# A change to a kernel

A Trainium2 kernel in Tile for eight cores. Each change is traced through the code before it is run; then its result is given, and at the end why.

## The inputs

From the reference program:

~~~python
kernel_name = 'mk_conv_seq_d2_conv_nchw128_r2_b4e403'
~~~

The reference program's inputs, by name, type and shape, before any split over the cores:

~~~text
x: bfloat16 [16, 64, 64, 64]
L0_conv_w1: bfloat16 [64, 64, 3, 3]
L0_conv_b1: bfloat16 [64]
L0_conv_w2: bfloat16 [64, 64, 3, 3]
L0_conv_b2: bfloat16 [64]
L1_conv_qkv_w: bfloat16 [192, 64]
L1_conv_o1_w: bfloat16 [64, 64]
L1_conv_o2_w: bfloat16 [64, 64]
L1_conv_kln_w: bfloat16 [8, 1, 8]
L1_conv_kln_b: bfloat16 [8, 1, 8]
L1_conv_vln_w: bfloat16 [8, 1, 8]
L1_conv_vln_b: bfloat16 [8, 1, 8]
~~~

## The kernel

This version passes the check below.

~~~python
import numpy as np
from concourse import mybir, bass
from concourse.masks import make_identity
from concourse.libnrt import PhysicalAddress, get_dma_mask_from_physical, logical_to_physical_core_id
ACTF = mybir.ActivationFunctionType
ALU = mybir.AluOpType
AX = mybir.AxisListType
BF = mybir.dt.bfloat16
F32 = mybir.dt.float32
ENG = mybir.EngineType
def input_shard_spec():
    return {"x": (("core_a", "core_b", "hbm"), None, None, None)}
def kernel(tc, ins, outs):
    nc = tc.nc
    out = outs[0]
    x = ins["x"]
    N = 4096
    idx = np.arange(128)
    eye = np.eye(128, dtype=np.float32)
    same = (idx[:, None] // 8 == idx[None, :] // 8).astype(np.float32)
    hm = (idx[:, None] % 64 // 8 == np.arange(8)[None, :]).astype(np.float32)
    gones = (idx[:, None] // 8 == np.arange(16)[None, :]).astype(np.float32)
    half = (idx[:, None] // 64 == idx[None, :] // 64).astype(np.float32)
    mats = nc.inline_tensor(np.concatenate([eye - same / 8.0, gones, half], axis=1).astype(np.float32))
    msk = nc.inline_tensor(np.concatenate([same[:, :64] / N, same[:, :64], hm], axis=1).astype(np.float32))
    with (
        tc.sbuf_pool(name="sb", bufs=1) as sb,
        tc.sbuf_pool(name="wk", bufs=2) as wk,
        tc.psum_pool(name="pp", bufs=1) as pp,
    ):
        zz = sb.tile([128, 512], BF, name="zz")
        nc.vector.memset(zz[:], 0.0)
        xs = [sb.tile([128, 34, 64], BF, name=f"xs{i}") for i in range(2)]
        nc.gpsimd.dma_start(out=xs[0][64:128, 0:18, :], in_=x[0][:, 31:49, :])
        ident = sb.tile([128, 128], BF, name="ident")
        make_identity(nc, ident[:])
        ident = ident[:]
        wn = sb.tile([128, 576], BF, name="wn")
        nc.sync.dma_start(out=wn[0:64, :], in_=ins["L0_conv_w1"].rearrange("o i a b -> o (i a b)"))
        nc.scalar.dma_start(out=wn[64:128, :], in_=ins["L0_conv_w2"].rearrange("o i a b -> o (i a b)"))
        nc.sync.dma_start(out=xs[0][0:64, 1:18, :], in_=x[0][:, 0:17, :])
        nc.sync.dma_start(out=xs[0][0:64, 18:34, :], in_=x[0][:, 17:33, :])
        nc.scalar.dma_start(out=xs[0][64:128, 18:33, :], in_=x[0][:, 49:64, :])
        nc.sync.dma_start(out=xs[1][0:64, 1:34, :], in_=x[1][:, 0:33, :])
        nc.sync.dma_start(out=xs[1][64:128, 0:33, :], in_=x[1][:, 31:64, :])
        warm = sb.tile([128, 1], F32, name="warm")
        nc.scalar.activation(warm[:], zz[:, 0:1], ACTF.Sqrt)
        bias_h = sb.tile([128, 2], BF, name="bias_h")
        for h in range(2):
            for j in range(2):
                nc.gpsimd.dma_start(out=bias_h[64 * h:64 * h + 64, j:j + 1], in_=ins[f"L0_conv_b{j + 1}"].rearrange("(a b) -> a b", b=1))
        mat = sb.tile([128, 272], BF, name="mat")
        nc.gpsimd.dma_start(out=mat[:], in_=mats[:])
        mk = sb.tile([128, 136], F32, name="mk")
        nc.gpsimd.dma_start(out=mk[:], in_=msk[:])
        qkvw = ins["L1_conv_qkv_w"].rearrange("(h t d) i -> t h d i", t=3, d=8)
        wvk = sb.tile([128, 2, 64], BF, name="wvk")
        lm = sb.tile([128, 2, 64], BF, name="lm")
        on2 = sb.tile([64, 2, 64], BF, name="on2")
        nc.gpsimd.dma_start(out=wvk[0:64, 0, :], in_=qkvw[2])
        nc.gpsimd.dma_start(out=wvk[64:128, 0, :], in_=qkvw[1])
        nc.gpsimd.dma_start(out=lm[0:64, 0, :], in_=ins["L1_conv_o1_w"][:, :])
        nc.gpsimd.dma_start(out=lm[64:128, 0, :], in_=qkvw[0])
        nc.gpsimd.dma_start(out=on2[:, 0, :], in_=ins["L1_conv_o2_w"][:, :])
        kb = sb.tile([64, 2, 64], BF, name="kb")
        for j, n in enumerate(("L1_conv_kln_w", "L1_conv_kln_b")):
            src = ins[n].rearrange("h a d -> a (h d)").broadcast_to((64, 64))
            nc.gpsimd.dma_start(out=kb[:, j, :], in_=src)
        colh = sb.tile([128, 2], BF, name="colh")
        for j, s in enumerate(("w", "b")):
            nc.gpsimd.dma_start(out=colh[0:64, j:j + 1], in_=ins[f"L1_conv_vln_{s}"].rearrange("h a d -> (h d) a"))
            nc.gpsimd.dma_start(out=colh[64:128, j:j + 1], in_=ins[f"L1_conv_kln_{s}"].rearrange("h a d -> (h d) a"))
        XT = [sb.tile([128, 34, 66], BF, name=f"XT{i}") for i in range(2)]
        T = [sb.tile([128, 66, 34], BF, name=f"T{i}") for i in range(2)]
        XF = [sb.tile([128, 32, 64], BF, name=f"XF{i}") for i in range(2)]
        OA = [sb.tile([128, 32, 64], BF, name=f"OA{i}") for i in range(2)]
        stage = [sb.tile([128, 8, 2048], BF, name=f"stage{i}") for i in range(2)]
        for i in range(2):
            nc.vector.memset(xs[i][0:64, 0:1, :], 0.0)
            nc.vector.memset(xs[i][64:128, 33:34, :], 0.0)
            for j in (0, 65):
                nc.vector.memset(XT[i][:, :, j:j + 1], 0.0)
                nc.vector.memset(T[i][:, j:j + 1, :], 0.0)
            nc.vector.memset(T[i][0:64, :, 0:1], 0.0)
            nc.vector.memset(T[i][64:128, :, 33:34], 0.0)
        MT = [sb.tile([128, 128], BF, name=f"MT{i}") for i in range(2)]
        o2bd = sb.tile([128, 128], BF, name="o2bd")
        nc.gpsimd.memset(o2bd[:], 0.0)
        rh = [sb.tile([128, 64], BF, name=f"rh{i}") for i in range(2)]
        centre_t = mat[:, 0:128]
        gones_t = mat[:, 128:144]
        half_t = mat[:, 144:272]
        W1 = sb.tile([128, 9, 64], BF, name="W1")
        W2 = sb.tile([128, 9, 64], BF, name="W2")
        bias = sb.tile([128, 2], F32, name="bias")
        nc.vector.tensor_copy(bias[:, 0:1], bias_h[:, 0:1])
        nc.vector.tensor_scalar(bias[:, 1:2], bias_h[:, 1:2], 1.0 / 3.0, None, op0=ALU.mult)
        def one(tag, shape, dt=F32):
            return pp.tile([128, *shape], dt, name=f"p{tag}", tag=f"p{tag}")
        def pair(n, shape):
            return [one(f"{n}{h}", shape) for h in "ab"]
        def small(n, shape, dt=F32):
            return one(f"s{n}", shape, dt)
        def spin(t, n):
            for _ in range(n):
                nc.tensor.matmul(t[:], zz[:, 0:128], zz[:], start=True, stop=True)
        def weights():
            pz = one("2a", [512])
            spin(pz, 6)
            for n, a, b in ((0, 0, 5), (1, 5, 9)):
                pw = small(n, [8, 128], BF)
                for t in range(a, b):
                    for c in range(2):
                        nc.tensor.transpose(pw[64 * c:64 * c + 64, t - a, :], wn[:, t:t + 568:9], ident)
                nc.scalar.copy(W1[:, a:b, :], pw[:, 0:b - a, 0:64])
                nc.vector.tensor_scalar(W2[:, a:b, :], pw[:, 0:b - a, 64:128], 1.0 / 3.0, None, op0=ALU.mult)
            nc.vector.tensor_copy(XT[1][:, :, 1:65], xs[1][:])
            for t in (wvk, lm, on2):
                nc.gpsimd.tensor_copy(t[:, 1, :], t[:, 0, :])
        nc.vector.tensor_copy(XT[0][:, 0:18, 1:65], xs[0][:, 0:18, :])
        nc.vector.tensor_copy(XT[0][:, 18:34, 1:65], xs[0][:, 18:34, :])
        b1 = bias[:, 0:1]
        b2 = bias[:, 1:2]
        TAPS = (3, 4, 5, 6, 7, 8, 0, 1, 2)
        def conv1(i, row, rows, n, mid=None):
            ps = pair(n, [16, 32])
            for k, t in enumerate(TAPS):
                if mid and k == 6:
                    mid()
                dy, dx = divmod(t, 3)
                for r in range(2):
                    for c in range(2):
                        nc.tensor.matmul(
                            ps[r][64 * c:64 * c + 64, 0:rows, :],
                            W1[64 * r:64 * r + 64, t, :],
                            XT[i][64 * r:64 * r + 64, row + dy:row + dy + rows, 32 * c + dx:32 * c + dx + 32],
                            start=(k == 0), stop=(k == 8),
                        )
            return lambda: conv1_out(i, row, rows, ps)
        def conv1_out(i, row, rows, ps):
            for r in range(2):
                lo = 32 * r + row + 1
                for o, s, cs, ci, co in (
                    (0, 0, 128, slice(0, 32), slice(1, 33)),
                    (0, 64, 64, slice(0, 1), slice(33, 34)),
                    (64, 0, 64, slice(31, 32), slice(0, 1)),
                ):
                    dst = T[i][o:o + cs, lo:lo + rows, co]
                    src = ps[r][s:s + cs, 0:rows, ci]
                    if r == 0:
                        nc.scalar.activation(dst, src, ACTF.Relu, bias=b1[s:s + cs], scale=1.0)
                    else:
                        nc.vector.tensor_scalar(dst, src, b1[s:s + cs], 0.0, op0=ALU.add, op1=ALU.max)
        def conv2_mm(i, n, row, rows, res, mid=None):
            ps = pair(n, [16, 32])
            if res:
                for r in range(2):
                    for c in range(2):
                        nc.tensor.matmul(ps[r][64 * c:64 * c + 64, 0:rows, :], ident[:, 64 * c:64 * c + 64], XT[i][:, row + 1:row + 1 + rows, 32 * r + 1:32 * r + 33], start=True, stop=False)
            for k, t in enumerate(TAPS):
                dy, dx = divmod(t, 3)
                if mid and k in mid:
                    mid[k]()
                for r in range(2):
                    for c in range(2):
                        lo = 32 * c + row + dy
                        nc.tensor.matmul(
                            ps[r][64 * c:64 * c + 64, 0:rows, :],
                            W2[64 * r:64 * r + 64, t, :],
                            T[i][64 * r:64 * r + 64, lo:lo + rows, dx:dx + 32],
                            start=(k == 0 and not res), stop=(k == 8),
                        )
            return ps
        def conv2(i, row, rows, n):
            conv2_out(i, row, rows, conv2_mm(i, n, row, rows, False))
        def conv2_out(i, row, rows, ps, res=False):
            lo = row + 1
            for r in range(2):
                xv = XT[i][:, lo:lo + rows, 32 * r + 1:32 * r + 33]
                if res:
                    nc.scalar.activation(xv, ps[r][:, 0:rows, :], ACTF.Identity, bias=b2, scale=1.0)
                    continue
                nc.vector.scalar_tensor_tensor(out=xv, in0=ps[r][:, 0:rows, :], scalar=b2, in1=xv, op0=ALU.add, op1=ALU.add)
            if row == 0:
                nc.vector.tensor_copy(XT[i][0:64, 33, 1:65], XT[i][64:128, 1, 1:65])
            if row + rows == 32:
                nc.vector.tensor_copy(XT[i][64:128, 0, 1:65], XT[i][0:64, 32, 1:65])
        def conv_last(i, n, row, rows, res=False):
            conv_last_out(i, row, rows, conv2_mm(i, n, row, rows, res), res)
        def conv_last_out(i, row, rows, ps, res=False):
            for r in range(2):
                dst = XF[i][:, row:row + rows, 32 * r:32 * r + 32]
                src = ps[r][:, 0:rows, :]
                if not res:
                    xv = XT[i][:, row + 1:row + 1 + rows, 32 * r + 1:32 * r + 33]
                    nc.vector.scalar_tensor_tensor(out=xv, in0=src, scalar=b2, in1=xv, op0=ALU.add, op1=ALU.add)
                    nc.vector.tensor_scalar(dst, xv, 0.0, None, op0=ALU.max)
                elif r == 0 or res == 2:
                    nc.scalar.activation(dst, src, ACTF.Relu, bias=b2, scale=1.0)
                else:
                    nc.vector.tensor_scalar(dst, src, b2, 0.0, op0=ALU.add, op1=ALU.max)
        def piece(i, conv, row, rows, n):
            if conv == 5:
                conv_last(i, n, row, rows)
            elif conv % 2 == 0:
                conv1(i, row, rows, n)()
            else:
                conv2(i, row, rows, n)
        def conv_round(i, rnd, n):
            conv, k = divmod(rnd, 2)
            piece(i, conv, 16 * k, 16, n)
        WVK = sb.tile([128, 128], BF, name="WVK")
        O1T = sb.tile([128, 64], BF, name="O1T")
        WQT = sb.tile([128, 64], BF, name="WQT")
        QB = sb.tile([128, 64], BF, name="QB")
        KD = sb.tile([128, 64], BF, name="KD")
        GT = sb.tile([128, 64], BF, name="GT")
        XQ = sb.tile([128, 2048], BF, name="XQ")
        Q = sb.tile([128, 64], F32, name="Q")
        WW = sb.tile([64, 64], F32, name="WW")
        BK = sb.tile([64, 64], BF, name="BK")
        rhc = sb.tile([128, 64], BF, name="rhc")
        col = sb.tile([128, 3], F32, name="col")
        bvm = sb.tile([64, 64], BF, name="bvm")
        def l1_setup(part):
            if part == 0:
                p = small(0, [128])
                nc.tensor.matmul(p[:], wvk[:].rearrange("p a b -> p (a b)"), centre_t, start=True, stop=True)
                nc.scalar.copy(WVK[:], p[:])
                p = small(1, [64])
                nc.tensor.matmul(p[:], on2[:].rearrange("p a b -> p (a b)"), ident[0:64, 0:64], start=True, stop=True)
                nc.scalar.copy(o2bd[0:64, 0:64], p[0:64, :])
                nc.scalar.copy(o2bd[64:128, 64:128], p[64:128, :])
            elif part == 1:
                p = small(0, [64])
                lmf = lm[:].rearrange("p a b -> p (a b)")
                nc.tensor.matmul(p[:], lmf[0:64], ident[0:64, 0:64], start=True, stop=True)
                nc.scalar.copy(O1T[:], p[:])
                nc.gpsimd.tensor_copy(QB[0:64, :], O1T[0:64, :])
                p = small(1, [64])
                nc.tensor.matmul(p[:], lmf[64:128], ident[64:128, 64:128], start=True, stop=True)
                nc.scalar.copy(WQT[:], p[:])
                nc.gpsimd.tensor_copy(col[:, 0:2], colh[:])
                nc.gpsimd.tensor_scalar(col[:, 2:3], col[:, 0:1], 1.0 / N, None, op0=ALU.mult)
                for j, dst in ((0, WW), (1, BK)):
                    nc.gpsimd.tensor_tensor(dst[:], kb[:, j, :], mk[0:64, 0:64], op=ALU.mult)
                    nc.gpsimd.tensor_scalar(dst[:], dst[:], col[0:64, 0:1], None, op0=ALU.mult)
                nc.gpsimd.tensor_scalar(bvm[:], mk[0:64, 64:128], col[0:64, 1:2], None, op0=ALU.mult)
                nc.gpsimd.tensor_copy(rhc[0:64, :], ident[0:64, 0:64])
            else:
                p = small(1, [64])
                nc.tensor.matmul(p[64:128, :], bvm[:], O1T[0:64, :], start=True, stop=True)
                nc.scalar.copy(Q[64:128, :], p[64:128, :])
                nc.gpsimd.tensor_copy(QB[64:128, :], Q[64:128, :])
                nc.gpsimd.tensor_scalar(KD[64:128, :], ident[64:128, 64:128], col[64:128, 1:2], None, op0=ALU.mult)
                nc.gpsimd.tensor_scalar(rhc[64:128, :], Q[64:128, :], col[64:128, 1:2], None, op0=ALU.mult)
        S, SQ, PK, SD, RR = {}, {}, {}, {}, {}
        def xchunk(i, q):
            return XF[i][:, 8 * q:8 * q + 8, :].rearrange("p a b -> p (a b)")
        def kv_cm(i, q, n, defer=False):
            xf = xchunk(i, q)
            cm = [one(t, [512]) for t in n] if isinstance(n, tuple) else pair(n, [512])
            for h in range(2):
                for c in range(2):
                    nc.tensor.matmul(cm[h][64 * c:64 * c + 64], WVK[64 * h:64 * h + 64, 64 * c:64 * c + 64], xf[64 * h:64 * h + 64, :], start=True, stop=True)
            sq = [wk.tile([128, 512], BF, name="sq", tag="sq", bufs=6) for _ in range(2)]
            SQ[i, q] = sq
            def square(h):
                nc.scalar.activation(sq[h][:], cm[h][:], ACTF.Square)
            if defer:
                return square
            square(0)
            square(1)
        def kv_pk(i, q, n, dve=(0, 0)):
            xf = xchunk(i, q)
            pk = pair(n, [4, 128])
            for s in range(4):
                for h in range(2):
                    for c in range(2):
                        m = 2 * s + c
                        nc.tensor.matmul(pk[h][64 * c:64 * c + 64, s, :], xf[64 * h:64 * h + 64, 64 * m:64 * m + 64], WVK[64 * h:64 * h + 64, :], start=True, stop=True)
            st = S[i, q]
            PK[i, q] = pk
            for h in range(2):
                if dve is None:
                    continue
                if dve[h]:
                    nc.vector.tensor_copy(st[:, 4 * h:4 * h + 4, 0:64], pk[h][:, :, 0:64])
                else:
                    nc.scalar.copy(st[:, 4 * h:4 * h + 4, 0:64], pk[h][:, :, 0:64])
        def kv_tok(i, q, n):
            xf = xchunk(i, q)
            pk = [one(t, [4, 128]) for t in n] if isinstance(n, tuple) else pair(n, [4, 128])
            for s in range(4):
                for h in range(2):
                    for c in range(2):
                        m = 2 * s + c
                        nc.tensor.matmul(pk[h][64 * c:64 * c + 64, s, :], xf[64 * h:64 * h + 64, 64 * m:64 * m + 64], WVK[64 * h:64 * h + 64, :], start=True, stop=True)
            st = wk.tile([128, 8, 144], BF, name="st", tag="st", bufs=4)
            S[i, q] = st
            sqt = wk.tile([128, 128, 8], BF, name="sqt", tag="sqt", bufs=2)
            for h in range(2):
                nc.scalar.activation(sqt[:, 64 * h:64 * h + 64, :].rearrange("p a d -> p (a d)"), pk[h][:].rearrange("p a b -> p (a b)"), ACTF.Square)
            a1 = wk.tile([128, 128, 4], F32, name="a1", tag="a1", bufs=2)
            nc.gpsimd.tensor_tensor(a1[:], sqt[:, :, 0:4], sqt[:, :, 4:8], op=ALU.add)
            a2 = wk.tile([128, 128, 2], F32, name="a2", tag="a2", bufs=2)
            nc.gpsimd.tensor_tensor(a2[:], a1[:, :, 0:2], a1[:, :, 2:4], op=ALU.add)
            ssq = wk.tile([128, 8, 16], F32, name="ssq", tag="ssq", bufs=2)
            nc.gpsimd.tensor_tensor(ssq[:].rearrange("p a (b o) -> p (a b) o", o=1), a2[:, :, 0:1], a2[:, :, 1:2], op=ALU.add)
            PK[i, q] = pk
            SQ[i, q] = ssq
        def tok_copy(i, q, dve=False):
            for h in range(2):
                cp = nc.vector.tensor_copy if dve and h else nc.scalar.copy
                cp(S[i, q][:, 4 * h:4 * h + 4, 0:128], PK[i, q][h][:])
        def tok_norm(i, q, defer=False):
            return kv_norm(i, q, S[i, q], SQ[i, q][:], None, defer)
        def kv_ss(i, q, n, eng=None, defer=False):
            eng = eng or nc.vector
            ssp = small(n, [8, 16])
            for h in range(2):
                for s in range(4):
                    nc.tensor.matmul(ssp[:, 4 * h + s, :], SQ[i, q][h][:, 128 * s:128 * s + 128], gones_t, start=True, stop=True)
            st = wk.tile([128, 8, 144], BF, name="st", tag="st", bufs=4)
            S[i, q] = st
            return kv_norm(i, q, st, ssp[:], eng, defer)
        def v_copy(i, q):
            for h in range(2):
                nc.scalar.copy(S[i, q][:, 4 * h:4 * h + 4, 0:64], PK[i, q][h][:, :, 0:64])
        def kv_norm(i, q, st, ss, eng=None, defer=False):
            eng = eng or nc.vector
            sd = wk.tile([128, 8, 16], F32, name="sd", tag="sd", bufs=3)
            SD[i] = sd
            nc.scalar.activation(sd[:], ss, ACTF.Sqrt, scale=1.0 / 7.0)
            sde = wk.tile([128, 8, 16], F32, name="sde", tag="sde", bufs=3)
            eng.tensor_scalar(sde[:], sd[:], 1e-5, None, op0=ALU.add)
            pr = wk.tile([128, 8, 8], F32, name="pr", tag="pr", bufs=3)
            eng.tensor_tensor(pr[:], sde[:, :, 0:8], sde[:, :, 8:16], op=ALU.mult)
            rr = wk.tile([128, 8, 8], F32, name="rr", tag="rr", bufs=3)
            def recip():
                nc.vector.reciprocal(rr[:], pr[:])
            def cols():
                nc.gpsimd.tensor_scalar(st[:, :, 136:144], sd[:, :, 0:8], 1e-5, None, op0=ALU.add)
                nc.gpsimd.tensor_tensor(st[:, :, 128:136], rr[:], sde[:, :, 8:16], op=ALU.mult)
            RR[i, q] = rr
            if defer:
                return recip, cols
            recip()
            cols()
        def kv_k(i, q, pool=None):
            st, pk, rr = S[i, q], PK.get((i, q)), RR[i, q]
            if pool:
                kk = st[:, :, 64:128].rearrange("p g (h d) -> p g h d", d=8)
                pool.tensor_tensor(kk, kk, rr[:].rearrange("p g (h o) -> p g h o", o=1).broadcast_to((128, 8, 8, 8)), op=ALU.mult)
                return
            for h in range(2):
                g = slice(4 * h, 4 * h + 4)
                nc.vector.tensor_tensor(
                    st[:, g, 64:128].rearrange("p g (h d) -> p g h d", d=8),
                    pk[h][:, :, 64:128].rearrange("p g (h d) -> p g h d", d=8),
                    rr[:, g, :].rearrange("p g (h o) -> p g h o", o=1).broadcast_to((128, 4, 8, 8)),
                    op=ALU.mult,
                )
        R = {}
        def r_chunk(i, q):
            if q == 0:
                R[i] = small(1, [80])
            for g in range(8):
                st = S[i, q]
                nc.tensor.matmul(R[i][:], st[:, g, 0:128], st[:, g, 64:144], start=(q == 0 and g == 0), stop=(q == 3 and g == 7))
        MM = {}
        def mix_a(i, last):
            Rt = R[i]
            t1 = wk.tile([64, 64], BF, name="t1", tag="t1")
            sv = wk.tile([128, 1], F32, name="sv", tag="sv")
            j8 = wk.tile([128, 8], F32, name="j8", tag="j8")
            o1s = wk.tile([64, 64], BF, name="o1s", tag="o1s")
            if last is not None:
                nc.scalar.activation(warm[:], last, ACTF.Gelu)
            nc.vector.scalar_tensor_tensor(out=j8[0:64], in0=Rt[0:64, 64:72], scalar=1.0, in1=mk[0:64, 128:136], op0=ALU.mult, op1=ALU.mult, accum_out=sv[0:64, 0:1])
            nc.vector.scalar_tensor_tensor(out=j8[64:128], in0=Rt[64:128, 72:80], scalar=col[64:128, 2:3], in1=mk[64:128, 128:136], op0=ALU.mult, op1=ALU.mult, accum_out=sv[64:128, 0:1])
            nc.vector.tensor_tensor(t1[:], Rt[0:64, 0:64], WW[:], op=ALU.mult)
            nc.vector.tensor_scalar(o1s[:], O1T[0:64, :], sv[0:64, 0:1], None, op0=ALU.mult)
            MM[i] = t1, o1s, sv
        def mix_g(i):
            t1, o1s, sv = MM[i]
            G = small(0, [64])
            nc.tensor.matmul(G[64:128, :], t1[:], O1T[0:64, :], start=True, stop=False)
            nc.tensor.matmul(G[64:128, :], BK[:], o1s[:], start=False, stop=True)
            nc.vector.scalar_tensor_tensor(out=rh[i][64:128, :], in0=Q[64:128, :], scalar=sv[64:128, 0:1], in1=G[64:128, :], op0=ALU.mult, op1=ALU.add)
        def mix_b(i):
            Mp = small(1, [2, 64])
            lmf = lm[:].rearrange("p a b -> p (a b)")
            nc.tensor.matmul(Mp[:], lmf, rhc[:].rearrange("p (o c) -> p o c", o=1).broadcast_to((128, 2, 64)), start=True, stop=False)
            nc.tensor.matmul(Mp[:], lmf[64:128], rh[i][64:128].rearrange("p (o c) -> p o c", o=1).broadcast_to((64, 2, 64)), start=False, stop=True)
            nc.vector.tensor_tensor(MT[i][:], Mp[:].rearrange("p a b -> p (a b)"), half_t, op=ALU.mult)
        def mix_q():
            Rt = R[1]
            t1 = wk.tile([64, 64], F32, name="tq", tag="tq")
            td = wk.tile([128, 64], BF, name="td", tag="td")
            sv = wk.tile([128, 1], F32, name="sv", tag="sv")
            j8 = wk.tile([128, 8], F32, name="j8", tag="j8")
            nc.vector.scalar_tensor_tensor(out=j8[0:64], in0=Rt[0:64, 64:72], scalar=1.0, in1=mk[0:64, 128:136], op0=ALU.mult, op1=ALU.mult, accum_out=sv[0:64, 0:1])
            nc.vector.scalar_tensor_tensor(out=j8[64:128], in0=Rt[64:128, 72:80], scalar=col[64:128, 2:3], in1=mk[64:128, 128:136], op0=ALU.mult, op1=ALU.mult, accum_out=sv[64:128, 0:1])
            nc.vector.tensor_tensor(t1[:], Rt[0:64, 0:64], WW[:], op=ALU.mult)
            nc.vector.scalar_tensor_tensor(out=td[64:128], in0=ident[64:128, 64:128], scalar=sv[64:128, 0:1], in1=KD[64:128], op0=ALU.mult, op1=ALU.add)
            nc.vector.scalar_tensor_tensor(out=td[0:64], in0=BK[:], scalar=sv[0:64, 0:1], in1=t1[:], op0=ALU.mult, op1=ALU.add)
            return td
        def mix_r(td):
            G = small(0, [64])
            for h in (0, 64):
                nc.tensor.matmul(G[h:h + 64, :], td[:], QB[:], start=True, stop=True)
            nc.vector.tensor_copy(GT[:], G[:])
        def xq(q, tag, copy=True):
            p = one(tag, [512])
            x = xchunk(1, q)
            for h in (0, 64):
                nc.tensor.matmul(p[h:h + 64], WQT[h:h + 64, :], x[h:h + 64, :], start=True, stop=True)
            if copy:
                nc.scalar.copy(XQ[:, 512 * q:512 * q + 512], p[:])
            return p
        UP = {}
        def u_o(lo, n, tag):
            p = one(tag, [512])[:, 0:n]
            x = XF[1][:].rearrange("p a b -> p (a b)")[:, lo:lo + n]
            for h in (0, 64):
                nc.tensor.matmul(p[h:h + 64], O1T[h:h + 64, :], x[h:h + 64, :], start=True, stop=False)
            UP[lo] = p
        def u_q(lo, n, tag):
            if lo not in UP:
                u_o(lo, n, tag)
            p = UP[lo]
            for h in (0, 64):
                nc.tensor.matmul(p[h:h + 64], GT[h:h + 64, :], XQ[h:h + 64, lo:lo + n], start=False, stop=True)
            g1 = wk.tile([128, 512], BF, name="g1", tag="g1", bufs=4)
            nc.scalar.activation(g1[:, 0:n], p, ACTF.Gelu)
            G1[1, lo] = g1
        G1 = {}
        def u_a(i, lo, n, tag):
            p = one(tag, [512])[:, 0:n]
            x = XF[i][:].rearrange("p a b -> p (a b)")[:, lo:lo + n]
            nc.tensor.matmul(p, MT[i][:], x, start=True, stop=True)
            g1 = wk.tile([128, 512], BF, name="g1", tag="g1", bufs=4)
            nc.scalar.activation(g1[:, 0:n], p, ACTF.Gelu)
            G1[i, lo] = g1
        def u_b(i, lo, n, tag, dve=False):
            p = one(tag, [512])[:, 0:n]
            x = XF[i][:].rearrange("p a b -> p (a b)")[:, lo:lo + n]
            oa = OA[i][:].rearrange("p a b -> p (a b)")[:, lo:lo + n]
            g1 = G1[i, lo][:, 0:n]
            if not dve:
                nc.tensor.matmul(p, ident, x, start=True, stop=False)
            nc.tensor.matmul(p, o2bd[:], g1, start=dve, stop=True)
            if dve:
                u2 = wk.tile([128, 512], F32, name="u2", tag="u2", bufs=2)
                nc.vector.tensor_tensor(u2[:], p, x, op=ALU.add)
                p = u2[:]
            nc.scalar.activation(oa, p, ACTF.Gelu)
        def ship(cc, i, pc, lo, n):
            oa = OA[i][:].rearrange("p a b -> p (a b)")[:, lo:lo + n]
            order = (1, 4, 2, 5, 6, 3, 7)
            for arm in tc.SwitchCoreId([ENG.Pool, ENG.SP], n=128):
                rank = arm.logical % 8
                root_l = arm.logical - rank
                def phys(r):
                    return logical_to_physical_core_id(root_l + r, arm.pa.node_id, trn_type="TRN2")
                root = phys(0)
                rpa = PhysicalAddress.from_phys(root, node_id=arm.pa.node_id)
                base = 7 * (2 * i + pc)
                if rank == 0:
                    cc.wait_entry_barrier(synchronizes=[stage[i][:, 0, lo:lo + n]])
                    def put(eng, img, src):
                        d = out[img].rearrange("c (a h) w -> a c (h w)", a=2)
                        eng.dma_start(out=d[:, :, lo:lo + n], in_=src)
                    put(nc.sync, i, oa)
                    for m, r in enumerate(order):
                        cnt = bin(get_dma_mask_from_physical(phys(r), root)).count("1")
                        cc.wait_inc(cc.sems[base + r - 1], cnt, acquire=[stage[i][:, r, lo:lo + n]])
                        put(nc.gpsimd if n <= 512 and m % 2 == 0 else nc.sync, 2 * r + i, stage[i][:, r, lo:lo + n])
                else:
                    mask = get_dma_mask_from_physical(arm.pa.phys, root)
                    cc.remote_dma(stage[i][:, rank, lo:lo + n], oa, remote_sem=cc.sems[base + rank - 1],
                                  pid=rpa.pnc, routing_id=rpa.rid, dma_engine_mask=mask)
        with tc.collective(replica_groups=[list(range(8))], shared_outs=[stage[0][:], stage[1][:]], sems=35) as cc:
            with tc.manual_schedule(engines={ENG.PE}):
                weights()
                fill = ((0, 0, 8), (0, 8, 12), (0, 20, 12), (1, 0, 12), (1, 12, 8), (1, 20, 12))
                n = 0
                for g in range(5):
                    conv_round(0, 2 * g, n % 3)
                    conv_round(0, 2 * g + 1, (n + 1) % 3)
                    piece(1, *fill[g], (n + 2) % 3)
                    n += 3
                    if g in (2, 3, 4):
                        l1_setup(g - 2)
                conv_round(0, 10, 0)
                piece(1, *fill[5], 1)
            with tc.manual_schedule(engines={ENG.PE, ENG.Activation, ENG.DVE, ENG.Pool}):
                psl = conv2_mm(0, 0, 16, 16, False, {2: lambda: kv_tok(0, 0, 2), 4: lambda: kv_tok(0, 1, ("s0", "s1"))})
                tok_copy(0, 0)
                tok_copy(0, 1)
                conv_last_out(0, 16, 16, psl)
                tok_norm(0, 0)
                conv_round(1, 4, 1)
                kv_k(0, 0, nc.vector)
                kv_tok(0, 2, 2)
                tok_copy(0, 2, True)
                ev = conv1(1, 16, 16, 0)
                ev()
                tok_norm(0, 1)
                kv_k(0, 1, nc.vector)
                kv_tok(0, 3, ("s0", "1a"))
                r_chunk(0, 0)
                tok_norm(0, 2)
                tok_copy(0, 3)
                kv_k(0, 2, nc.vector)
                ps6 = conv2_mm(1, 2, 0, 16, True)
                conv2_out(1, 0, 16, ps6, True)
                n3 = tok_norm(0, 3, True)
                ps7 = conv2_mm(1, 0, 16, 16, False)
                r_chunk(0, 1)
                r_chunk(0, 2)
                conv2_out(1, 16, 16, ps7)
                n3[0]()
                n3[1]()
                kv_k(0, 3, nc.vector)
                ev = conv1(1, 0, 16, 1)
                r_chunk(0, 3)
                ev()
                mix_a(0, SD[0][:, 0, 0:1])
                ev = conv1(1, 16, 16, 2, lambda: mix_g(0))
                mix_b(0)
                ev()
                psl = conv2_mm(1, 1, 0, 8, False)
                u_a(0, 0, 512, "0a")
                u_a(0, 512, 512, "0b")
                u_a(0, 1024, 512, "s0")
                u_a(0, 1536, 512, "s1")
                conv_last_out(1, 0, 8, psl)
                u_b(0, 0, 512, "2a", True)
                u_b(0, 512, 512, "2b", True)
                ship(cc, 0, 0, 0, 1024)
                u_b(0, 1024, 512, "s0")
                u_b(0, 1536, 512, "s1")
                ship(cc, 0, 1, 1024, 1024)
                conv_last(1, 0, 8, 8)
                nc.scalar.activation(warm[:], OA[0][:, 31, 63:64], ACTF.Sqrt, scale=0.0)
                psl = conv2_mm(1, 2, 16, 8, False, {6: lambda: kv_cm(1, 0, ("s0", "s1"))})
                conv_last_out(1, 16, 8, psl)
                N = {}
                def cm1():
                    N["sq1"] = kv_cm(1, 1, 0, True)
                    N["sq1"](0)
                def ss0():
                    N[0] = kv_ss(1, 0, 0, None, True)
                    N["sq1"](1)
                psl = conv2_mm(1, 1, 24, 8, True, {2: cm1, 5: ss0})
                conv_last_out(1, 24, 8, psl, 1)
                N[0][0]()
                kv_pk(1, 0, 2, None)
                N[1] = kv_ss(1, 1, 0, nc.gpsimd, True)
                N[0][1]()
                kv_k(1, 0)
                sq2 = kv_cm(1, 2, 0, True)
                sq2(0)
                v_copy(1, 0)
                sq2(1)
                N[1][0]()
                N[1][1]()
                kv_pk(1, 1, 1, None)
                kv_k(1, 1)
                spin(small(1, [512]), 3)
                sq3 = kv_cm(1, 3, 2, True)
                N[2] = kv_ss(1, 2, 0, None, True)
                N[2][0]()
                N[2][1]()
                sq3(0)
                sq3(1)
                kv_pk(1, 2, 0, None)
                kv_k(1, 2)
                r_chunk(1, 0)
                N[3] = kv_ss(1, 3, 0, None, True)
                v_copy(1, 1)
                v_copy(1, 2)
                N[3][0]()
                N[3][1]()
                r_chunk(1, 1)
                kv_pk(1, 3, 2, None)
                v_copy(1, 3)
                kv_k(1, 3)
                nc.scalar.activation(warm[:], S[1, 3][:, 7, 63:64], ACTF.Gelu)
                xq(0, "1a")
                xq(1, "1b")
                r_chunk(1, 2)
                r_chunk(1, 3)
                xq(2, "0a")
                N["q3"] = xq(3, "0b", False)
                td = mix_q()
                u_o(0, 256, "2a")
                u_o(256, 256, "2b")
                mix_r(td)
                nc.vector.tensor_copy(XQ[:, 1536:2048], N["q3"][:])
                u_o(512, 512, "1a")
                u_q(0, 256, "2a")
                u_q(256, 256, "2b")
                u_b(1, 0, 256, "0a")
                u_o(1024, 512, "1b")
                u_b(1, 256, 256, "s0")
                ship(cc, 1, 0, 0, 512)
                u_q(512, 512, "1a")
                u_q(1024, 512, "1b")
                u_b(1, 512, 512, "2a")
                ship(cc, 1, 1, 512, 512)
                u_q(1536, 512, "s1")
                u_b(1, 1024, 512, "2b")
                u_b(1, 1536, 512, "0b")
                ship(cc, 1, 2, 1024, 1024)
~~~

## The check

Each version is built for the chip and then run in the instruction-level simulator with its race detector on. The run must end, and the outputs must be finite and agree with the reference within bounds. A version can fail by a data race, a semaphore race, a deadlock, NaN or inf, wrong values, a read of memory that it has not written, or a refusal by the build. The simulator fills memory that was never written with NaN and refuses most reads of bytes that still belong to an earlier tile. Tile gives a tile its slot at its first write; tiles of one tag take their slots in the order in which the code first writes them, while other ready work may be reordered; a deadlock over slots is found when the kernel is built.

## Change 1, to the kernel above

~~~diff
--- before.py
+++ after.py
@@ -152,7 +152,7 @@
                     else:
                         nc.vector.tensor_scalar(dst, src, b1[s:s + cs], 0.0, op0=ALU.add, op1=ALU.max)
         def conv2_mm(i, n, row, rows, res, mid=None):
-            ps = pair(n, [16, 32])
+            ps = [one(t, [16, 32]) for t in n] if isinstance(n, tuple) else pair(n, [16, 32])
             if res:
                 for r in range(2):
                     for c in range(2):
@@ -273,7 +273,7 @@
             square(1)
         def kv_pk(i, q, n, dve=(0, 0)):
             xf = xchunk(i, q)
-            pk = pair(n, [4, 128])
+            pk = [one(t, [4, 128]) for t in n] if isinstance(n, tuple) else pair(n, [4, 128])
             for s in range(4):
                 for h in range(2):
                     for c in range(2):
@@ -288,7 +288,7 @@
                     nc.vector.tensor_copy(st[:, 4 * h:4 * h + 4, 0:64], pk[h][:, :, 0:64])
                 else:
                     nc.scalar.copy(st[:, 4 * h:4 * h + 4, 0:64], pk[h][:, :, 0:64])
-        def kv_tok(i, q, n):
+        def kv_tok(i, q, n, dve=False):
             xf = xchunk(i, q)
             pk = [one(t, [4, 128]) for t in n] if isinstance(n, tuple) else pair(n, [4, 128])
             for s in range(4):
@@ -300,14 +300,25 @@
             S[i, q] = st
             sqt = wk.tile([128, 128, 8], BF, name="sqt", tag="sqt", bufs=2)
             for h in range(2):
-                nc.scalar.activation(sqt[:, 64 * h:64 * h + 64, :].rearrange("p a d -> p (a d)"), pk[h][:].rearrange("p a b -> p (a b)"), ACTF.Square)
+                dst = sqt[:, 64 * h:64 * h + 64, :].rearrange("p a d -> p (a d)")
+                if dve:
+                    kv = st[:, 4 * h:4 * h + 4, 0:128]
+                    nc.vector.tensor_copy(kv, pk[h][:])
+                if dve and h:
+                    nc.vector.tensor_tensor(dst.rearrange("p (a b) -> p a b", a=4), kv, kv, op=ALU.mult)
+                else:
+                    nc.scalar.activation(dst, pk[h][:].rearrange("p a b -> p (a b)"), ACTF.Square)
+            PK[i, q] = pk
+            if dve:
+                return lambda: tok_tree(i, q, sqt)
+            tok_tree(i, q, sqt)
+        def tok_tree(i, q, sqt):
             a1 = wk.tile([128, 128, 4], F32, name="a1", tag="a1", bufs=2)
             nc.gpsimd.tensor_tensor(a1[:], sqt[:, :, 0:4], sqt[:, :, 4:8], op=ALU.add)
             a2 = wk.tile([128, 128, 2], F32, name="a2", tag="a2", bufs=2)
             nc.gpsimd.tensor_tensor(a2[:], a1[:, :, 0:2], a1[:, :, 2:4], op=ALU.add)
             ssq = wk.tile([128, 8, 16], F32, name="ssq", tag="ssq", bufs=2)
             nc.gpsimd.tensor_tensor(ssq[:].rearrange("p a (b o) -> p (a b) o", o=1), a2[:, :, 0:1], a2[:, :, 1:2], op=ALU.add)
-            PK[i, q] = pk
             SQ[i, q] = ssq
         def tok_copy(i, q, dve=False):
             for h in range(2):
@@ -317,7 +328,7 @@
             return kv_norm(i, q, S[i, q], SQ[i, q][:], None, defer)
         def kv_ss(i, q, n, eng=None, defer=False):
             eng = eng or nc.vector
-            ssp = small(n, [8, 16])
+            ssp = one(n, [8, 16])
             for h in range(2):
                 for s in range(4):
                     nc.tensor.matmul(ssp[:, 4 * h + s, :], SQ[i, q][h][:, 128 * s:128 * s + 128], gones_t, start=True, stop=True)
@@ -333,10 +344,11 @@
             SD[i] = sd
             nc.scalar.activation(sd[:], ss, ACTF.Sqrt, scale=1.0 / 7.0)
             sde = wk.tile([128, 8, 16], F32, name="sde", tag="sde", bufs=3)
-            eng.tensor_scalar(sde[:], sd[:], 1e-5, None, op0=ALU.add)
             pr = wk.tile([128, 8, 8], F32, name="pr", tag="pr", bufs=3)
-            eng.tensor_tensor(pr[:], sde[:, :, 0:8], sde[:, :, 8:16], op=ALU.mult)
             rr = wk.tile([128, 8, 8], F32, name="rr", tag="rr", bufs=3)
+            def scales():
+                eng.tensor_scalar(sde[:], sd[:], 1e-5, None, op0=ALU.add)
+                eng.tensor_tensor(pr[:], sde[:, :, 0:8], sde[:, :, 8:16], op=ALU.mult)
             def recip():
                 nc.vector.reciprocal(rr[:], pr[:])
             def cols():
@@ -344,7 +356,8 @@
                 nc.gpsimd.tensor_tensor(st[:, :, 128:136], rr[:], sde[:, :, 8:16], op=ALU.mult)
             RR[i, q] = rr
             if defer:
-                return recip, cols
+                return recip, cols, scales
+            scales()
             recip()
             cols()
         def kv_k(i, q, pool=None):
@@ -364,7 +377,7 @@
         R = {}
         def r_chunk(i, q):
             if q == 0:
-                R[i] = small(1, [80])
+                R[i] = one("1b" if i else "s1", [80])
             for g in range(8):
                 st = S[i, q]
                 nc.tensor.matmul(R[i][:], st[:, g, 0:128], st[:, g, 64:144], start=(q == 0 and g == 0), stop=(q == 3 and g == 7))
@@ -521,6 +534,7 @@
                 r_chunk(0, 1)
                 r_chunk(0, 2)
                 conv2_out(1, 16, 16, ps7)
+                n3[2]()
                 n3[0]()
                 n3[1]()
                 kv_k(0, 3, nc.vector)
@@ -539,77 +553,77 @@
                 conv_last_out(1, 0, 8, psl)
                 u_b(0, 0, 512, "2a", True)
                 u_b(0, 512, 512, "2b", True)
+                tree0 = kv_tok(1, 0, 1, True)
                 ship(cc, 0, 0, 0, 1024)
+                tree0()
                 u_b(0, 1024, 512, "s0")
                 u_b(0, 1536, 512, "s1")
                 ship(cc, 0, 1, 1024, 1024)
                 conv_last(1, 0, 8, 8)
                 nc.scalar.activation(warm[:], OA[0][:, 31, 63:64], ACTF.Sqrt, scale=0.0)
-                psl = conv2_mm(1, 2, 16, 8, False, {6: lambda: kv_cm(1, 0, ("s0", "s1"))})
-                conv_last_out(1, 16, 8, psl)
-                N = {}
+                conv_last(1, 2, 16, 8)
+                N = [tok_norm(1, 0, True)]
+                N[0][2]()
+                N[0][0]()
                 def cm1():
-                    N["sq1"] = kv_cm(1, 1, 0, True)
-                    N["sq1"](0)
-                def ss0():
-                    N[0] = kv_ss(1, 0, 0, None, True)
-                    N["sq1"](1)
-                psl = conv2_mm(1, 1, 24, 8, True, {2: cm1, 5: ss0})
+                    kv_cm(1, 1, 0)
+                def cm2():
+                    N.append(kv_cm(1, 2, 2, True))
+                    N[1](0)
+                psl = conv2_mm(1, ("s0", "s1"), 24, 8, True, {3: cm1, 7: cm2})
+                kv_k(1, 0, nc.gpsimd)
                 conv_last_out(1, 24, 8, psl, 1)
-                N[0][0]()
-                kv_pk(1, 0, 2, None)
-                N[1] = kv_ss(1, 1, 0, nc.gpsimd, True)
+                n1 = kv_ss(1, 1, "1a", nc.gpsimd, True)
+                kv_pk(1, 1, 0, None)
+                spin(one("1b", [512]), 3)
+                n1[2]()
+                N[1](1)
+                sq3 = kv_cm(1, 3, ("s0", "s1"), True)
+                sq3(0)
+                n2 = kv_ss(1, 2, "1a", None, True)
+                sq3(1)
+                kv_pk(1, 2, 2, None)
+                n1[0]()
+                kv_k(1, 1)
+                v_copy(1, 1)
+                n2[2]()
+                n2[0]()
+                r_chunk(1, 0)
+                n3 = kv_ss(1, 3, "1a", None, True)
+                kv_pk(1, 3, ("s0", "s1"), None)
+                n3[2]()
+                kv_k(1, 2)
+                v_copy(1, 2)
                 N[0][1]()
-                kv_k(1, 0)
-                sq2 = kv_cm(1, 2, 0, True)
-                sq2(0)
-                v_copy(1, 0)
-                sq2(1)
-                N[1][0]()
-                N[1][1]()
-                kv_pk(1, 1, 1, None)
-                kv_k(1, 1)
-                spin(small(1, [512]), 3)
-                sq3 = kv_cm(1, 3, 2, True)
-                N[2] = kv_ss(1, 2, 0, None, True)
-                N[2][0]()
-                N[2][1]()
-                sq3(0)
-                sq3(1)
-                kv_pk(1, 2, 0, None)
-                kv_k(1, 2)
-                r_chunk(1, 0)
-                N[3] = kv_ss(1, 3, 0, None, True)
-                v_copy(1, 1)
-                v_copy(1, 2)
-                N[3][0]()
-                N[3][1]()
-                r_chunk(1, 1)
-                kv_pk(1, 3, 2, None)
+                n1[1]()
+                n2[1]()
+                n3[0]()
+                n3[1]()
                 v_copy(1, 3)
                 kv_k(1, 3)
+                xq(0, "0a")
+                xq(1, "0b")
                 nc.scalar.activation(warm[:], S[1, 3][:, 7, 63:64], ACTF.Gelu)
-                xq(0, "1a")
-                xq(1, "1b")
+                r_chunk(1, 1)
                 r_chunk(1, 2)
+                xq(2, "2a")
+                q3 = xq(3, "2b", False)
                 r_chunk(1, 3)
-                xq(2, "0a")
-                N["q3"] = xq(3, "0b", False)
                 td = mix_q()
-                u_o(0, 256, "2a")
-                u_o(256, 256, "2b")
+                u_o(0, 256, "1a")
+                u_o(256, 256, "s1")
                 mix_r(td)
-                nc.vector.tensor_copy(XQ[:, 1536:2048], N["q3"][:])
-                u_o(512, 512, "1a")
-                u_q(0, 256, "2a")
-                u_q(256, 256, "2b")
-                u_b(1, 0, 256, "0a")
-                u_o(1024, 512, "1b")
+                nc.vector.tensor_copy(XQ[:, 1536:2048], q3[:])
+                u_o(512, 512, "0a")
+                u_q(0, 256, "1a")
+                u_q(256, 256, "s1")
+                u_b(1, 0, 256, "0b")
+                u_o(1024, 512, "2a")
                 u_b(1, 256, 256, "s0")
                 ship(cc, 1, 0, 0, 512)
-                u_q(512, 512, "1a")
-                u_q(1024, 512, "1b")
-                u_b(1, 512, 512, "2a")
+                u_q(512, 512, "0a")
+                u_q(1024, 512, "2a")
+                u_b(1, 512, 512, "1a")
                 ship(cc, 1, 1, 512, 512)
                 u_q(1536, 512, "s1")
                 u_b(1, 1024, 512, "2b")
~~~

### Trace

1. The hunks in order.
- `conv2_mm`, `kv_pk`: `n` may be a tuple of PSUM tags.
- `kv_tok`: a `dve` flag. VectorE copies K and V into `st[:, ..., 0:128]`, VectorE squares half 1, and the Pool tree becomes the deferred `tok_tree`, which sets `SQ[i, q]`.
- `kv_ss`: `one(n, ...)` takes a full tag name. 
- `kv_norm`: the two `eng` operations move into `scales()`, and a deferred call returns `recip, cols, scales`.
- `r_chunk`: `R[1]` moves from tag ps1 to p1b.
- Image 0 tail: `n3[2]()` is added.
- Image 1: chunk 0 goes through `kv_tok(1, 0, 1, True)`, and the order of all norm, K, V and R calls and the PSUM tags is rewritten.

2. Image 0 after the `kv_norm` split. Chunks 0 to 2 do not defer, so `scales()`, `recip()`, `cols()` run in turn. Chunk 3 runs `n3[2]()`, `n3[0]()`, `n3[1]()`. So `sde` and `pr` are written before `reciprocal` reads `pr`, and `cols` comes last. `r_chunk(0, 3)` follows all three. Image 0's order is intact.

3. Is `kv_tok(1, 0, 1, True)` legal? `pk` takes p1a and p1b, last held by `psl` of `conv2_mm(1, 1, 0, 8, False)`, which `conv_last_out(1, 0, 8, psl)` has read. That call also wrote XF[1] rows 0 to 7, all of chunk 0. `dst` is [128, 512], and `a=4` turns it into [128, 4, 128], the shape of `kv`. The `tensor_tensor` reads SBUF twice at partition 0. The Pool tree touches only `sqt`, `a1`, `a2`, `ssq`, all SBUF, so GpSimd's lack of PSUM access, stated in the Trainium skill's PSUM page, is respected. `tree0()` sets `SQ[1, 0]` before `tok_norm(1, 0, True)` reads it.

4. Which slot does `S[1, 0]` hold? Tag "st" has 4 slots, and (0,0), (0,1), (0,2), (0,3) came first. The fifth tile, (1,0), takes the slot of (0,0), whose readers ended with `r_chunk(0, 0)`. The new tile is 8 groups of 144 columns. `kv_tok` writes columns 0:128 of each group. `kv_k(1, 0, nc.gpsimd)` rewrites 64:128 in place. Columns 128:144 have one writer only, `cols()`: `st[:, :, 136:144]` and `st[:, :, 128:136]`.

5. Could deferred pieces run too late for a reader? For image 1 the order in the new code is:
- `N = [tok_norm(1, 0, True)]`, `N[0][2]()`, `N[0][0]()`: scales and reciprocal of chunk 0, no `cols`.
- `kv_k(1, 0, nc.gpsimd)`, then chunk 1 and 2 work.
- `n2[2]()`, `n2[0]()`, `r_chunk(1, 0)`.
- `n3 = kv_ss(1, 3, "1a", None, True)`, `kv_pk(1, 3, ...)`, `n3[2]()`, `kv_k(1, 2)`, `v_copy(1, 2)`.
- `N[0][1]()`: `cols` of chunk 0.
So `r_chunk(1, 0)` stands before `N[0][1]()`. The latter is an unchanged line of the diff, but the call now sits above it.

6. What does `r_chunk(1, 0)` read? Each of its eight matmuls takes `st[:, g, 64:144]` as the moving operand. For g = 0, the middle g = 4 and g = 7 alike, columns 128:144 are in the operand, 16 columns per group. No earlier line has written them for this tile: step 4 lists the writers. Tile takes dependencies from the traced order, so the read gets no edge from the later `cols`; instead `cols` becomes a write after a read and waits for the matmul. The bytes are those that `cols` of chunk (0,0) left in the same slot. They still belong to the earlier tile, so the simulator's rule refuses the read; if it counted them as unwritten they would be NaN.

7. Do the other chunks share this? `n1[1]()`, `n2[1]()`, `n3[1]()` precede `r_chunk(1, 1)`, `r_chunk(1, 2)`, `r_chunk(1, 3)`. For those three all 144 columns are written: V by `v_copy`, K by `kv_k`, the rest by `cols`. Only chunk 0 is short.

8. Would the build find a slot cycle before that? Tags `sd`, `sde`, `pr`, `rr` have 3 slots. (1,3) is the eighth tile and reuses the slot of the fifth, (1,0). The Sqrt that writes `sd` of (1,3) on ScalarE thus waits for `N[0][1]()` on Pool, written later. Pool's earlier entries are `kv_k(1, 0, nc.gpsimd)` and `n1[2]()`, which need `rr` of (1,0) and `sd` of (1,1), both produced before. `N[0][1]()` also waits for `r_chunk(1, 0)` on the PE, ahead of the `kv_ss(1, 3)` matmuls. No arrow returns to the waiting Sqrt. `n3[2]()` on VectorE waits for the same Pool operations and nothing on Pool ahead of them needs it. The chain ends.

9. PSUM tags up to the finding. p0a/p0b: `conv_last(1, 0, 8, 8)`, then `cm1`, whose squares are issued at once, then `kv_pk(1, 1, 0, None)`. p2a/p2b: `conv_last(1, 2, 16, 8)`, `cm2`, both squares, `kv_pk(1, 2, 2, None)`. ps0/ps1: `psl`, evacuated by `conv_last_out(1, 24, 8, psl, 1)`, then `sq3`. p1a: `pk` of (1,0), then the `ssp` tiles one after another, each read by its Sqrt. p1b: `pk`, the `spin` tile, then `R[1]`. The `sq` tag needs 6 slots for three chunks and has 6. Each old tile's readers stand ahead of the new first write, so the PE does reach `r_chunk(1, 0)`.

10. The tail: `xq(0, "0a")` and `xq(1, "0b")` follow `kv_k(1, 1)` and `v_copy(1, 1)`; p2a and p2b follow chunk 2's reads; `u_o(256, 256, "s1")` and the G tile in ps0 follow chunk 3's. `R[1]` in p1b is not displaced before `mix_q`. Nothing further turns up there.

11. Weighing: the one fault is the early `r_chunk(1, 0)`. It is fixed by the code's order, with the PE in a manual schedule, so every schedule meets it. Pool cannot help, since its write is ordered after the read. No build-time cycle or illegal operand was found ahead of it. The forecast is a refused read of columns 128:144 of the chunk 0 `st` tile, with NaN as the less likely face of the same fault.

Verdict before the run: it reads memory that it has not written, or goes out of bounds (chance of passing: 4 in 100).

### Result

The version read memory that it had not written, or went out of bounds.

~~~text
concourse.bass_interp.WorkerFailure: Worker process crashed during simulation: 3 (exit code 1), 8 (exit code 1)
Worker 3 raised RuntimeError: Attempt to read data for sbuf tensor st_1601 (id: 95) accessed memory that's potentially conflicting with
- st_1025 (line 299, id: 49)
(The other workers' errors are in this exception's `raised`, and on stderr.)
~~~

## Trying a fix

Step 6 found this. In the message `st_1601` is the tile being read, likely `S[1, 0]`; line 299 and id 49 belong to `st_1025`, likely the slot's former tile `S[0, 0]`. The repair must run `N[0][1]()` before `r_chunk(1, 0)`.

~~~diff
--- before.py
+++ after.py
@@ -589,4 +589,5 @@
                 n2[2]()
                 n2[0]()
+                N[0][1]()
                 r_chunk(1, 0)
                 n3 = kv_ss(1, 3, "1a", None, True)
@@ -595,5 +596,4 @@
                 kv_k(1, 2)
                 v_copy(1, 2)
-                N[0][1]()
                 n1[1]()
                 n2[1]()
~~~

All 144 columns of chunk 0's tile are then written before its first matmul. The PE now waits for Pool's `cols`, which needs only `sd`, `sde` and `rr` of (1,0) and, ahead of it on Pool, `kv_k(1, 0, nc.gpsimd)` and `n1[2]()`; all their sources stand earlier, so no cycle appears. It also frees the slots that chunk 3 reuses before chunk 3 asks for them. A hidden later fault is the small remaining risk. Chance of passing: 92 in 100.

The patched version passed the check.

The run bears out the cause: with `N[0][1]()` ahead of `r_chunk(1, 0)` the check passes, though the patched version was not run on a chip. The patch cures the fault and keeps the change otherwise. It gives up the late place of chunk 0's `cols`, so the first R chunk of image 1 now waits for Pool's `cols` as well as for Pool's `kv_k(1, 0, nc.gpsimd)`. Moving `r_chunk(1, 0)` below the old `N[0][1]()` would also give the order. The moved call writes only to the `st` tile `S[1, 0]`, so the pass shows that `st_1601` is that tile; that `st_1025` is `S[0, 0]` is inferred from the slot order of step 4.

## Why change 1 failed

Tile takes dependencies from the order in which the code writes the accesses, so a writer written below a reader cannot feed it; the stated check then refuses bytes that still belong to an earlier tile. In the kernel before the change, `N[0][1]()` stood ahead of `r_chunk(1, 0)`. A chip would be harmed: stale columns would enter `R[1]` columns 64:80, which `mix_q` uses (not run).

The trace in hindsight. The forecast was right. Step 5 decided it by listing the calls in order; steps 4 and 6 added the sole writer of the last columns and the reused slot. The result settles step 11's choice between refusal and NaN: the read was refused. It also bears out step 8, since the build finished and the simulator ran. The patched version passed, so no second fault that the check can see lay behind the first, as steps 7, 9 and 10 had found.

To carry over. When a change reorders deferred pieces that each fill part of a tile, list the columns each piece writes and check that all of them stand ahead of the first read spanning those columns, above all where the tile reuses a slot.
